# A change to a kernel

A Trainium2 kernel in raw Bass. Each change is traced through the code before it is run; then its result is given, and at the end why.

## The inputs

From the reference program:

~~~python
kernel_name = 'mk_gnn_preln_d1_gnn_r8_10062d'
_drawn_inputs = setup_inputs
def setup_inputs(seed: int=0):
    np.random.seed(seed)
    _w = jnp.asarray
    def _rec_inputs():
        import jax
        import jax.numpy as jnp
        _gk = jax.random.key(seed)
        x = -0.0003713 + 1 * jax.random.normal(jax.random.fold_in(_gk, 1), (6250, 256), jnp.float32)
        _s = jax.random.randint(jax.random.fold_in(_gk, 2), (50000,), 0, 6250, jnp.int32)
        _d = jax.random.randint(jax.random.fold_in(_gk, 3), (50000,), 0, 6250, jnp.int32)
        _loop = jnp.arange(6250, dtype=jnp.int32)
        src = jnp.concatenate([_s, _d, _loop])
        dst = jnp.concatenate([_d, _s, _loop])
        _o = jnp.argsort(dst, stable=True)
        src = src[_o]
        dst = dst[_o]
        edge_attr_96 = -4.21973e-05 + 0.999841 * jax.random.normal(jax.random.fold_in(_gk, 12), (106250, 96), jnp.float32)
        return (x, src, dst, edge_attr_96)
    x, src, dst, edge_attr_96 = _rec_inputs()
    def _L0_gnn_setup():
        import jax, jax.numpy as jnp
        import numpy as np
        N_NODES = 6250
        N_EDGES = 100000
        EDGE_F = 96
        NODE_F = 256
        GLOB_F = 64
        HIDDEN = 1024
        N_GRAPHS = 8
        MLP_IN = NODE_F + 3 * EDGE_F + GLOB_F
        key = jax.random.key(seed)
        ks = jax.random.split(key, 9)
        x = jax.random.normal(ks[0], (N_NODES, NODE_F), dtype=jnp.float32)
        edge_attr = jax.random.normal(ks[1], (N_EDGES, EDGE_F), dtype=jnp.float32)
        u = jax.random.normal(ks[2], (N_GRAPHS, GLOB_F), dtype=jnp.float32)
        W1 = jax.random.normal(ks[3], (MLP_IN, HIDDEN), dtype=jnp.float32) * (1.0 / np.sqrt(MLP_IN))
        b1 = jax.random.normal(ks[4], (HIDDEN,), dtype=jnp.float32) * 0.01
        W2 = jax.random.normal(ks[5], (HIDDEN, NODE_F), dtype=jnp.float32) * (1.0 / np.sqrt(HIDDEN))
        b2 = jax.random.normal(ks[6], (NODE_F,), dtype=jnp.float32) * 0.01
        edge_index = jax.random.randint(ks[7], (2, N_EDGES), 0, N_NODES, dtype=jnp.int64 if jax.config.jax_enable_x64 else jnp.int32)
        batch = jnp.sort(jax.random.randint(ks[8], (N_NODES,), 0, N_GRAPHS, dtype=jnp.int32))
        return {'x': x, 'edge_attr': edge_attr, 'u': u, 'W1': W1, 'b1': b1, 'W2': W2, 'b2': b2, 'edge_index': edge_index, 'batch': batch}
    _L0_gnn_all = _L0_gnn_setup()
    _L0_gnn_in = {k: v for k, v in _L0_gnn_all.items() if k in ('u', 'W1', 'b1', 'W2', 'b2')}
    del _L0_gnn_all
    return {'x': x, 'src': src, 'dst': dst, 'edge_attr_96': edge_attr_96, 'L0_gnn_u': _L0_gnn_in['u'], 'L0_gnn_W1': _L0_gnn_in['W1'], 'L0_gnn_b1': _L0_gnn_in['b1'], 'L0_gnn_W2': _L0_gnn_in['W2'], 'L0_gnn_b2': _L0_gnn_in['b2']}
def setup_inputs(seed=0):
    import zlib
    import numpy as np
    out = dict(_drawn_inputs(seed))
    spreads = {}
    factors = {'L0_gnn_b1': 8.0, 'L0_gnn_b2': 8.0}
    for name, (base, spread) in spreads.items():
        noise = np.random.default_rng([zlib.crc32(name.encode()), seed]).standard_normal(out[name].shape)
        drawn = base * np.exp(spread * noise) if base else spread * noise
        out[name] = jnp.asarray(drawn.astype(out[name].dtype))
    for name, factor in factors.items():
        out[name] = (out[name] * factor).astype(out[name].dtype)
    return out
~~~

## The kernel

This version passes the check below. Parts that the changes do not touch are left out, as marked.

~~~python
import itertools
import concourse.bass as bass
from concourse import mybir
P = 128
def gnn_block(nc, x, dst, edge, u, W1, b1, W2, b2, out):
    f32, f32r, i32, bf16 = mybir.dt.float32, mybir.dt.float32r, mybir.dt.int32, mybir.dt.bfloat16
    ALU, ACT, AX = mybir.AluOpType, mybir.ActivationFunctionType, mybir.AxisListType
    N, D = x.shape
    NE, F = edge.shape
    G = u.shape[1]
    H = W1.shape[1]
    HC = H // P
    K = D + 3 * F
    assert K + G == W1.shape[0]
    KC = K // P
    KR = K - KC * P
    CAT = KC * P + 3 * KR
    FMAX = 3.3895e38
    EPS = 1e-5
    PER = -(-N // P)
    TWICE = PER * P - N
    LOW = [2, 2, 5, 5, 8, 8, 9, 9, 10, 10, 10, 10, 10, 10, 11, 11, 12, 12, 12, 12, 13, 13, 13, 13, 14, 14, 14, 14, 15, 15, 15, 15,
           15, 15, 15, 15, 16, 16, 16, 16, 17, 17, 17, 17, 18, 18, 18, 18, 20]
    CAP = [15, 15, 15, 15, 16, 16, 17, 17, 17, 17, 17, 17, 18, 18, 19, 19, 19, 19, 19, 19, 20, 20, 20, 20, 21, 21, 21, 21, 22, 22,
           22, 22, 23, 23, 24, 24, 24, 24, 25, 25, 27, 27, 28, 28, 29, 31, 32, 35, 40]
    assert len(LOW) == len(CAP) == PER
    BATCHES = [[(4, 5)], [(6, 7)], [(8, 9), (44,)], [(10, 11), (45,)], [(12, 13), (46,)], [(14, 15), (47,)], [(16, 17), (48,)],
               [(18, 19), (42, 43)], [(20, 21), (40, 41)], [(22, 23), (38, 39)], [(24, 25), (36, 37)], [(26, 27), (34, 35)],
               [(28, 29), (32, 33)], [(0, 1), (2, 3)], [(30, 31)]]
    NB = len(BATCHES)
    NCH = NB * HC
    groups, tiles = [], []
    g_of, t_of = [], []
    for b, gs in enumerate(BATCHES):
        g_of.append(list(range(len(groups), len(groups) + len(gs))))
        t_of.append(list(range(len(tiles), len(tiles) + sum(len(g) for g in gs))))
        k = 0
        for g in gs:
            lo, hi = LOW[g[0]], CAP[g[0]]
            assert all(LOW[i] == lo and CAP[i] == hi for i in g) and list(g) == list(range(g[0], g[0] + len(g)))
            groups.append((g[0], len(g), lo, hi - lo, k, len(tiles)))
            tiles.extend(g)
            k += len(g)
    assert sorted(tiles) == list(range(PER)) and len(tiles) == PER
    NG = len(groups)
    assert all(len(gs) <= 2 for gs in BATCHES)
    ELL, ES = 56, 26
    assert all(n * (k1 + k2) <= ELL and n * k2 <= ES for _, n, k1, k2, _, _ in groups)
    MASKED = 4
    assert all(k2 <= k1 or a < MASKED for a, _, k1, k2, _, _ in groups)
    KM = max(k2 for _, _, _, k2, _, _ in groups)
    XS = 4
    WARM = 52
    def width(b):
        return len(t_of[b])
    def before_in_slot(b, k):
        older = [c for c in range(b) if width(c) > k]
        return t_of[older[-1]][k] if older else None
    SC = 850
    SR = NE // SC
    STEP = 50
    SPR = SC // STEP
    NS = NE // STEP
    assert SR * SC == NE and SR <= P and SPR * STEP == SC and NS * STEP == NE
    WIN = 21 * STEP
    MEAN = NE // N
    def part(q):
        w = 160 if q <= 8 else 232 if q <= 24 else 304
        return max(0, MEAN * q + STEP // 2 - w // 2), w
    assert max(sum(part(q)) for q in range(PER + 1)) <= WIN
    ON_ACT = list(range(1, 45, 2))
    ON_DVE = [q for q in range(PER + 1) if q not in ON_ACT]
    ROW = 250
    NROW = NE // ROW
    assert NROW * ROW == NE
    def sbuf(name, shape, dt=f32):
        return nc.alloc_sbuf_tensor(name, shape, dt)
# ... lines 78 to 91 left out
    SLOT = (ELL + ES) * F
    work = sbuf("work", [P, 2 * SLOT])
    ell = [work[:, i * SLOT:i * SLOT + ELL * F] for i in range(2)]
    es = [work[:, i * SLOT + ELL * F:(i + 1) * SLOT] for i in range(2)]
    mk = sbuf("mk", [P, PER, KM])
    mb = sbuf("mb", [P, MASKED, KM])
    nid, oidx, idx1, idx2 = (sbuf(n, [P, PER], i32) for n in ("nid", "oidx", "idx1", "idx2"))
    rc = sbuf("rc", [P, PER])
    ident = sbuf("ident", [P, P])
# ... lines 101 to 107 left out
    xrf = xr[:, :, :, :].rearrange("p s k d -> p (s k d)")
    sd = es[0][:, 0:SC + 1].bitcast(i32)
    sbad = es[0][:, SC + 1:2 * SC + 1]
    gcmp = catf[0:SR, 0:SPR * P // 2].bitcast(bf16).rearrange("p (r n) -> p r n", n=P)
    dw = xrf[:, 0:WIN].bitcast(i32)
    first_edges = groups[0][1] * (groups[0][2] + groups[0][3]) * F
    assert first_edges + 2 * H <= ELL * F
    raw1 = [t.rearrange("p (c h) -> p c h", h=H) for t in (ell[1][:, 0:2 * H], ell[0][:, first_edges:first_edges + 2 * H])]
    raw1r = hff[:, 0:H]
    raw2 = xrf[:, 2 * 4 * D:4 * 4 * D].rearrange("p (c d) -> p c d", d=D)
    assert HC * D == 2 * 4 * D and H == 2 * 4 * P
    w1u = es[1][0:G, 0:H]
    u0, b1c = sbuf("u0", [G, 1]), sbuf("b1c", [P, HC])
    junkd, junka = ([catf[:, a + 304 * i:a + 304 * (i + 1)] for i in range(2)] for a in (1216, 1824))
# ... lines 122 to 135 left out
    ki, ti_, bi_, di_ = (sbuf(n, [P, PER], i32) for n in ("ki", "ti", "bi", "di"))
    dg, ba, s2, ef, t1, last1, last2 = (sbuf(n, [P, PER]) for n in ("dg", "ba", "s2", "ef", "t1", "last1", "last2"))
    wiota = ident
    nodeT = work[:, SLOT:SLOT + N]
    eT = work[:, SLOT + N:SLOT + N + ROW]
    gdst = work[0:1, SLOT + N + ROW:SLOT + N + 2 * ROW].bitcast(i32)
    assert N + 2 * ROW <= SLOT
    def psum(name, shape):
        return nc.alloc_psum_tensor(name, shape, f32)
    l1ps = [psum(f"l1ps{i}", [P, 4 * P]) for i in range(2)]
    yps = [psum(f"yps{i}", [P, 2 * D]) for i in range(4)]
    tps, tpr = psum("tps", [P, 4 * P]), psum("tpr", [P, 4 * P])
    S = nc.alloc_semaphore
    consts, seam_free = S("consts"), S("seam_free")
    sd_in, seam_in, dstp_in, w1a_in, w1b_in, w1r_in, w2_in, c_in, win_in = (S(n) for n in
        ("sd_in", "seam_in", "dstp_in", "w1a_in", "w1b_in", "w1r_in", "w2_in", "c_in", "win_in"))
    coarse, counted, row_ready = S("coarse"), S("counted"), S("row_ready")
    thr_ready, act_counts, dve_counts = S("thr_ready"), S("act_counts"), S("dve_counts")
    w_hi, w_pool, bias_ps, bias_set = S("w_hi"), S("w_pool"), S("bias_ps"), S("bias_set")
    e_step, warm_up, ident_ready, low_ps, low_out = (S(n) for n in ("e_step", "warm_up", "ident_ready", "low_ps", "low_out"))
    idx_ready, mask_ready, bad_ready, bad_ps, bad_step, flag_ready = (S(n) for n in
        ("idx_ready", "mask_ready", "bad_ready", "bad_ps", "bad_step", "flag_ready"))
    dve_step, dve_turn, mb_step, t1_step = S("dve_step"), S("dve_turn"), S("mb_step"), S("t1_step")
    x_in = [S(f"x_in{i}") for i in range(XS)]
    stored = [S(f"stored{i}") for i in range(XS)]
    ell_in = [S(f"ell_in{i}") for i in range(2)]
    masked, tree_done = S("masked"), S("tree_done")
    var_ready, std_ready, ln_done = S("var_ready"), S("std_ready"), S("ln_done")
    h_done, outs_done, over_done, trans_done = S("h_done"), S("outs_done"), S("over_done"), S("trans_done")
    hiT_done, loT_done, rem_hi, rem_lo = S("hiT_done"), S("loT_done"), S("rem_hi"), S("rem_lo")
    l1_done, hi_done, lo_done, l2_done = S("l1_done"), S("hi_done"), S("lo_done"), S("l2_done")
    xb_done, evac_done = S("xb_done"), S("evac_done")
    g_in, g_used, g_upd, g_done, g_out, gt_in, gt_used = (S(n) for n in
        ("g_in", "g_used", "g_upd", "g_done", "g_out", "gt_in", "gt_used"))
    dstp = nc.dram_tensor("dstp", [NS + WIN // STEP, STEP], i32, kind="Internal").ap()
    gsum = nc.dram_tensor("gsum", [N, F], f32, kind="Internal").ap()
    gmax = nc.dram_tensor("gmax", [N, F], f32, kind="Internal").ap()
    gcnt = nc.dram_tensor("gcnt", [N, 1], f32, kind="Internal").ap()
    dst_row = dst.rearrange("(r c) -> r c", c=ROW)
    dst_sd = dst.rearrange("(r c) -> r c", c=SC)
    XUSES = [[b for b in range(NB) if b % XS == i] for i in range(XS)]
    def xs_count(b):
        return 16 * sum(width(c) for c in range(b + 1) if c % XS == b % XS)
    def ell_count(g):
        return 32 * sum(groups[c][1] for c in range(g + 1) if c % 2 == g % 2)
    def evac_count(b, bank=1):
        return sum((width(c) + 1) // 2 for c in range(b)) + min(bank + 1, (width(b) + 1) // 2)
    def ybank(b, j):
        return yps[b % 2 * 2 + j // 2]
    def ks(j):
        return slice(j * P, (j + 1) * P)
    LOWS = [(raw1[1][:, c, a:a + 4 * P], w1h[:, 2 + c, a:a + 4 * P], w1l[:, 2 + c, a:a + 4 * P], slice(0, P), 1) for c in range(2) for a in (0, 4 * P)]
    LOWS += [(raw1r[0:3 * KR, a:a + 4 * P], w1r[:, a:a + 4 * P], w1r[KR:2 * KR, a:a + 4 * P], slice(KR, 2 * KR), 2) for a in (0, 4 * P)]
    LOWS += [(raw2[:, c:c + 2, :], w2h[:, c:c + 2, :], w2l[:, c:c + 2, :], slice(0, P), 3) for c in range(0, HC, 2)]
    W1_LOWS = 4
    def low_bank(i):
        return (l1ps[0], l1ps[1], yps[1], yps[2])[i % 4]
    EARLY = 8
    assert max(BATCHES[0][0] + BATCHES[1][0]) < EARLY and min(BATCHES[0][0] + BATCHES[1][0]) >= MASKED
    assert width(0) == width(1) == 2 and len(groups) > 2 and g_of[1] == [1]
    def trans_at(b, k):
        return HC - 1 if b == 1 else (3, 4, 6, 7)[k]
    def trans_bank(b, k):
        return yps[2 + b] if b < 2 and k == 1 else tps
    with nc.Block() as block:
        @block.sync
        def _(sp):
            sp.dma_start(sd[0:SR, 0:SC], dst_sd).then_inc(sd_in, 16)
            sp.wait_ge(seam_free, 2)
            sp.dma_start(dstp[0:NS, :], dst.rearrange("(r c) -> r c", c=STEP)).then_inc(dstp_in, 16)
            sp.dma_start(dstp[NS:NS + WIN // STEP, :], tail[:, :]).then_inc(dstp_in, 16)
            sp.dma_start(sd[0:SR - 1, SC:SC + 1], dst_sd[1:SR, 0:1], allow_slow_non_contiguous=True).then_inc(seam_in, 16)
            sp.wait_ge(win_in, 16)
# ... lines 209 to 219 left out
            with sp.If(general > 0):
                sp.wait_ge(bias_ps, 1)
                for p, gout in enumerate((gsum, gmax)):
                    with sp.Fori(0, NROW) as r:
                        sp.wait_ge(g_used, r + (p * NROW + 1))
                        sp.dma_start(gdst, dst_row[bass.ds(r, 1), :]).then_inc(g_in, 16)
                        sp.dma_start(eT[0:F, :], edge[bass.ds(r * ROW, ROW), :].rearrange("e f -> f e"), allow_slow_non_contiguous=True).then_inc(g_in, 16)
                    sp.wait_ge(g_done, p + 1)
                    sp.dma_start(gout.rearrange("n f -> f n"), nodeT[0:F, :], allow_slow_non_contiguous=True).then_inc(g_out, 16)
# ... lines 229 to 232 left out
        def _(pool):
# ... lines 234 to 246 left out
            pool.iota(trow[:, :], pattern=[[1, PER]], base=127 * 2048 * 64, channel_multiplier=0, **kw)
            pool.iota(iotak[:, :], pattern=[[1, KM]], base=0, channel_multiplier=0, **kw)
            for row, table in ((lowrow, LOW), (caprow, CAP)):
                for v in sorted(set(table)):
                    a = table.index(v)
                    pool.memset(row[:, a:a + table.count(v)], float(v))
            pool.memset(ones_f[:, :], 1.0)
            pool.memset(bad[:, :], 0.0).then_inc(consts, 1)
            pool.wait_ge(row_ready, 1)
            pool.wait_ge(dstp_in, 32)
            pool.indirect_dma_start(out=dw[:, :], out_offset=None, in_=dstp,
                                    in_offset=bass.IndirectOffsetOnAxis(ap=rowi[:, 0:1], axis=0)).then_inc(win_in, 16)
            pool.wait_ge(w1a_in, 16)
            pool.tensor_copy(w1h[:, 0:2, :], raw1[0]).then_inc(w_pool, 1)
            pool.wait_ge(w_pool, 1)
            pool.tensor_tensor(out=w1l[:, 0:2, :], in0=raw1[0], in1=w1h[:, 0:2, :], op=ALU.subtract).then_inc(w_pool, 1)
            def gather_x(b, ks_):
                if b >= XS and ks_[0] == 0:
                    pool.wait_ge(stored[b % XS], xs_count(b - XS))
                for k in ks_:
                    i = tiles[t_of[b][k]]
                    pool.indirect_dma_start(out=xr[:, b % XS, k, :], out_offset=None, in_=x,
                                            in_offset=bass.IndirectOffsetOnAxis(ap=nid[:, i:i + 1], axis=0)).then_inc(x_in[b % XS], 16)
            def gather_edges(g, idx, lo, kk):
                a, n, k1, k2, _, _ = groups[g]
                for j in range(n):
                    at = (j * (k1 + k2) + lo) * F
                    pool.indirect_dma_start(out=ell[g % 2][:, at:at + kk * F], out_offset=None, in_=edge,
                                            in_offset=bass.IndirectOffsetOnAxis(ap=idx[:, a + j:a + j + 1], axis=0)).then_inc(ell_in[g % 2], 16)
            def gather_group(g):
                _, _, k1, k2, _, _ = groups[g]
                if g >= 2:
                    pool.wait_ge(tree_done, g - 1)
                gather_edges(g, idx1, 0, k1)
                gather_edges(g, idx2, k1, k2)
            def scatter(b):
                for k, t in enumerate(t_of[b]):
                    i = tiles[t]
                    pool.wait_ge(evac_done, evac_count(b, k // 2))
                    pool.indirect_dma_start(out=out, out_offset=bass.IndirectOffsetOnAxis(ap=oidx[:, i:i + 1], axis=0),
                                            in_=xr[:, b % XS, k, :], in_offset=None,
                                            bounds_check=N - 1, oob_is_err=False).then_inc(stored[b % XS], 16)
            pool.wait_ge(idx_ready, 1)
            gather_x(0, [0])
            pool.wait_ge(idx_ready, 2)
            gather_edges(0, idx1, 0, groups[0][2])
            pool.wait_ge(idx_ready, 3)
            gather_edges(0, idx2, groups[0][2], groups[0][3])
            gather_x(0, list(range(1, width(0))))
            pool.wait_ge(flag_ready, 1)
            general = pool.value_load(flag[0:1, 0:1], min_val=0, max_val=1)
            def gather_general(g):
                a, n, _, _, _, _ = groups[g]
                with pool.If(general > 0):
                    pool.wait_ge(g_out, 48)
                    pool.wait_ge(gt_used, g)
                    for j in range(n):
                        for lo, size, rows in ((0, F, gsum), (F, F, gmax), (2 * F, 1, gcnt)):
                            pool.indirect_dma_start(out=gst[:, j, lo:lo + size], out_offset=None, in_=rows,
                                                    in_offset=bass.IndirectOffsetOnAxis(ap=nid[:, a + j:a + j + 1], axis=0)).then_inc(gt_in, 16)
            gather_general(0)
            pool.wait_ge(w_pool, 2)
            gather_group(1)
            for s in range(-1, NB + 1):
                if s + 2 < NB:
                    if s == 0:
                        pool.wait_ge(low_ps, len(LOWS))
                    gather_x(s + 2, list(range(width(s + 2))))
                for i, g in enumerate(g_of[s + 1] if s + 1 < NB else []):
                    if g + 1 < NG:
                        gather_general(g + 1)
                    if g == 0:
                        pool.wait_ge(idx_ready, 6)
                        pool.wait_ge(low_ps, W1_LOWS)
                    if g + 2 < NG:
                        gather_group(g + 2)
                    if i == 0 and s >= 1:
                        scatter(s - 1)
                if s + 1 >= NB:
                    scatter(s - 1)
            for i in range(XS):
                pool.wait_ge(stored[i], xs_count(XUSES[i][-1]))
        @block.scalar
        def _(act):
            act.wait_ge(consts, 2)
            act.activation(warm[:, 0:1], pid[:, :], ACT.Sign)
            act.wait_ge(ident_ready, 1)
            act.activation(negid[:, :], ident[:, :], ACT.Copy, scale=-1.0).then_inc(ident_ready, 1)
            act.wait_ge(thr_ready, 1)
            act.wait_ge(win_in, 16)
            for i, q in enumerate(ON_ACT):
                lo, w = part(q)
                act.wait_ge(act_counts, max(i - 1, 0))
                act.activation(junka[i % 2][:, 0:w], dw[:, lo:lo + w], ACT.Sign, bias=thrh[:, q:q + 1], scale=-1.0,
                               accum_out=cnt[:, q:q + 1]).then_inc(act_counts, 1)
            act.wait_ge(w1b_in, 16)
# ... lines 343 to 348 left out
            for i, (_, _, low, rows, _) in enumerate(LOWS):
                act.wait_ge(low_ps, i + 1)
                ps = low_bank(i)[rows, :]
                act.activation(low, ps if len(low.shape) == 2 else ps.rearrange("p (c d) -> p c d", d=D), ACT.Copy).then_inc(low_out, 1)
            def root(b):
                n = width(b)
                act.wait_ge(var_ready, b + 1)
                act.activation(sd_[:, b % 2, 0:n], ve[:, b % 2, 0:n], ACT.Sqrt).then_inc(std_ready, 1)
            def mask(g, piece=0, pieces=1):
                a, n, k1, k2, _, _ = groups[g]
                if g == 1 and piece == 0:
                    act.wait_ge(bias_ps, 1)
                if g <= 2:
                    act.wait_ge(mask_ready, g)
                if piece == 0:
                    act.wait_ge(ell_in[g % 2], ell_count(g))
                for at in range(n * k2 * piece // pieces, n * k2 * (piece + 1) // pieces):
                    j, e = at // k2, at % k2
                    src = (j * (k1 + k2) + k1 + e) * F
                    last = act.activation(es[g % 2][:, at * F:(at + 1) * F], ell[g % 2][:, src:src + F], ACT.Copy, scale=mk[:, a + j, e:e + 1])
                if piece == pieces - 1:
                    last.then_inc(masked, 1)
            def relu(C):
                cols = width(C // HC) * P
                m = C % HC
                act.wait_ge(l1_done, C + 1)
                act.wait_ge(lo_done, max(C - 1, 0))
                act.activation(hf[C % 2][:, 0:cols], l1ps[C % 2][:, 0:cols], ACT.Relu, bias=b1e[:, m:m + 1])
                act.wait_ge(l2_done, max(C - 2, 0))
                act.activation(hh[C % 3][:, 0:cols], l1ps[C % 2][:, 0:cols], ACT.Relu, bias=b1e[:, m:m + 1]).then_inc(hi_done, 1)
            def norm(b, k):
                old = before_in_slot(b, k)
                if k == 0:
                    act.wait_ge(ln_done, b + 1)
                    if b:
                        act.wait_ge(xb_done, b)
                if old is not None:
                    act.wait_ge(trans_done, old + 1)
                act.activation(cat[:, k, 0:D], xr[:, b % XS, k, :], ACT.Relu, bias=off[:, b % 2, k:k + 1], scale=rs[:, b % 2, k:k + 1]).then_inc(h_done, 1)
            def means(g):
                a, n, _, _, k, t = groups[g]
                act.wait_ge(tree_done, g + 1)
                for j in range(n):
                    c, sc = cat[:, k + j, :], rc[:, a + j:a + j + 1]
                    act.activation(c[:, D + 2 * F:KC * P], c[:, D:D + F - KR], ACT.Copy, scale=sc)
                    act.activation(c[:, KC * P:CAT].rearrange("p (r k) -> p r k", k=KR), c[:, None, D + F - KR:D + F].broadcast_to([P, 3, KR]),
                                   ACT.Copy, scale=sc).then_inc(outs_done, 1)
            def in_hi(b, k):
                act.wait_ge(trans_done, t_of[b][k] + 1)
                if k == 0 and b >= 2:
                    act.wait_ge(l1_done, (b - 1) * HC)
                act.activation(inh[b % 2][:, :, ks(k)], trans_bank(b, k)[:, :].rearrange("p (c n) -> p c n", n=P), ACT.Copy).then_inc(hiT_done, 1)
            def rem_in_hi(b):
                n = width(b)
                act.wait_ge(trans_done, t_of[b][-1] + 1)
                act.activation(inr[b % 2][:, 0:n * P], tpr[0:3 * KR, 0:n * P], ACT.Copy).then_inc(rem_hi, 1)
            def groups_in(b):
                return g_of[b] if b < NB else []
            def in_high(b, k):
                if b < NB and k < width(b):
                    in_hi(b, k)
                    if k == width(b) - 1:
                        rem_in_hi(b)
# ... lines 412 to 437 left out
            mask(3, 0, 2)
            for s in range(1, NB):
                b = s + 1
                n, gs, ahead = width(b) if b < NB else 0, groups_in(b), groups_in(b + 1)
                for m in range(HC):
                    if m == 1:
                        for k in range(min(n, 1)):
                            norm(b, k)
                    if m == 2:
                        for k in range(1, min(n, 2)):
                            norm(b, k)
                    if m == 3 and n:
# ... lines 450 to 472 left out
        def _(pe):
# ... lines 474 to 479 left out
            def lows(i):
                raw, high, _, rows, ready = LOWS[i]
                n = raw.shape[0]
                pe.wait_ge(w_hi, ready)
                if i >= 4:
                    pe.wait_ge(low_out, i - 3)
                pe.matmul(low_bank(i)[0:n, :], ident[0:n, 0:n], raw, start=True, stop=False)
                pe.matmul(low_bank(i)[0:n, :], negid[0:n, 0:n], high, start=False, stop=True).then_inc(low_ps, 1)
# ... lines 488 to 497 left out
            def transposes(b, k):
# ... lines 499 to 503 left out
                if t >= 2 or trans_bank(b, k) is tps and t:
                    pe.wait_ge(loT_done, t if trans_bank(b, k) is tps else t_of[b][0])
                for c in range(KC):
                    pe.transpose(trans_bank(b, k)[:, ks(c)], cat[:, k, ks(c)], ident[:, :])
# ... lines 508 to 530 left out
            def layer2(C):
# ... lines 532 to 537 left out
                for j in range(n):
                    for wt in (w2h, w2l):
                        pe.matmul(ybank(b, j)[:, j % 2 * D:(j % 2 + 1) * D], hh[C % 3][:, ks(j)], wt[:, m, :],
                                  start=(m == 0 and j % 2 == 0 and wt is w2h), stop=False, skip_group_check=True)
                pe.wait_ge(lo_done, C + 1)
                for j in range(n):
# ... lines 544 to 553 left out
            for C in range(NCH):
# ... lines 555 to 560 left out
                if C >= 2 and m:
                    layer2(C - 2)
                for k in range(width(s + 1) if s + 1 < NB else 0):
                    if trans_at(s + 1, k) == m:
                        transposes(s + 1, k)
# ... lines 566 to 568 left out
        def _(dve):
            V = dve
# ... lines 571 to 583 left out
            dve.wait_ge(counted, 1)
            V.tensor_scalar(out=rowi[:, :], in0=tps[:, 0:1], scalar1=-1.0, scalar2=0.0, op0=ALU.add, op1=ALU.max).then_inc(row_ready, 1)
            V.tensor_scalar(out=rowf[:, :], in0=tps[:, 0:1], scalar1=-1.0, scalar2=0.0, op0=ALU.add, op1=ALU.max).then_inc(dve_step, 1)
            dve.wait_ge(dve_step, next(step))
            V.tensor_scalar(out=wstart[:, :], in0=rowf[:, :], scalar1=float(STEP), scalar2=None, op0=ALU.mult)
            dve.wait_ge(consts, 3)
            V.tensor_scalar(out=lorow[:, :], in0=lorow[:, :], scalar1=0.0, scalar2=None, op0=ALU.max).then_inc(e_step, 1)
            V.tensor_tensor(out=t1[:, :], in0=lowrow[:, :], in1=caprow[:, :], op=ALU.subtract).then_inc(t1_step, 1)
            V.tensor_scalar(out=last1[:, :], in0=lowrow[:, :], scalar1=-1.0, scalar2=float(NE), op0=ALU.mult, op1=ALU.add)
# ... lines 593 to 599 left out
            dve.wait_ge(dve_step, next(step))
            V.tensor_reduce(out=bad[0:SR, 1:2], in_=sbad[0:SR, :], axis=AX.X, op=ALU.max)
            dve.wait_ge(win_in, 16)
            for i, q in enumerate(ON_DVE):
                lo, w = part(q)
                dve.wait_ge(dve_counts, max(i - 1, 0))
                V.tensor_scalar(out=junkd[i % 2][:, 0:w], in0=dw[:, lo:lo + w], scalar1=thr[:, q:q + 1], scalar2=0.0, op0=ALU.is_lt, op1=ALU.add,
                                accum_out=cnt[:, q:q + 1]).then_inc(dve_counts, 1)
            dve.wait_ge(dve_counts, len(ON_DVE))
# ... lines 609 to 617 left out
            dve.wait_ge(dve_step, next(step))
            V.tensor_scalar(out=dg[:, :], in0=dg[:, :], scalar1=0.0, scalar2=127.0, op0=ALU.max, op1=ALU.min).then_inc(dve_step, 1)
            dve.wait_ge(dve_step, next(step))
            V.scalar_tensor_tensor(out=key[:, :], in0=dg[:, :], scalar=-2048.0 * 64.0, in1=key[:, :], op0=ALU.mult, op1=ALU.add).then_inc(dve_step, 1)
            V.tensor_scalar(out=basep[:, :], in0=thr[:, 0:1], scalar1=0.0, scalar2=None, op0=ALU.add)
            dve.wait_ge(dve_step, next(step))
            def order(r):
                V.max(out=top[:, r * 8:(r + 1) * 8], in_=key[:, :]).then_inc(dve_step, 1)
                dve.wait_ge(dve_step, next(step))
            def without(r):
                V.match_replace(out=key[:, :], in_to_replace=top[:, r * 8:(r + 1) * 8], in_values=key[:, :], imm_value=-1.0).then_inc(dve_step, 1)
                dve.wait_ge(dve_step, next(step))
            def indices(i):
# ... lines 631 to 640 left out
                V.tensor_tensor(out=ef[:, i], in0=ba[:, i], in1=dg[:, i], op=ALU.add).then_inc(dve_step, 1)
                V.tensor_tensor(out=idx1[:, i], in0=ba[:, i], in1=last1[:, i], op=ALU.min).then_inc(idx_ready, 1)
                dve.wait_ge(dve_step, next(step))
                V.tensor_tensor(out=s2[:, i], in0=ef[:, i], in1=t1[:, i], op=ALU.add).then_inc(dve_step, 1)
                dve.wait_ge(dve_step, next(step))
                V.tensor_scalar(out=s2[:, i], in0=s2[:, i], scalar1=0.0, scalar2=None, op0=ALU.max).then_inc(dve_step, 1)
                dve.wait_ge(dve_step, next(step))
                V.tensor_tensor(out=idx2[:, i], in0=s2[:, i], in1=last2[:, i], op=ALU.min).then_inc(idx_ready, 1)
                V.tensor_tensor(out=t1[:, i], in0=ba[:, i], in1=lowrow[:, i], op=ALU.add).then_inc(dve_step, 1)
                dve.wait_ge(dve_step, next(step))
            def overlap(i):
                w = i.stop - i.start
                return V.tensor_tensor(out=mk[:, i, :], in0=iotak[:, None, :].broadcast_to([P, w, KM]), in1=t1[:, i, None].broadcast_to([P, w, KM]), op=ALU.is_ge)
            early, late = slice(0, EARLY), slice(EARLY, PER)
            order(0)
# ... lines 656 to 664 left out
            V.tensor_tensor(out=ef[:, :], in0=ef[:, :], in1=s2[:, :], op=ALU.subtract)
            V.tensor_scalar(out=rc[:, :], in0=dg[:, :], scalar1=1.0, scalar2=None, op0=ALU.max)
            V.tensor_tensor(out=badw[:, 0, :], in0=cnt[:, :], in1=wcrow[:, :], op=ALU.is_ge)
            first_low = next(q for q in range(PER + 1) if part(q)[0] > 0)
# ... lines 669 to 672 left out
            dve.wait_ge(bad_step, 1)
            V.tensor_reduce(out=bad[:, 0:1], in_=badw[:, :, :].rearrange("p a q -> p (a q)"), axis=AX.X, op=ALU.max).then_inc(bad_ready, 1)
            V.reciprocal(rc[:, :], rc[:, :])
            overlap(slice(0, MASKED)).then_inc(mb_step, 1)
# ... lines 677 to 679 left out
            dve.wait_ge(dve_step, next(step))
            V.tensor_tensor(out=bad[0:1, 0:1], in0=bad[0:1, 0:1], in1=bad[0:1, 1:2], op=ALU.add).then_inc(dve_step, 1)
            dve.wait_ge(dve_step, next(step))
            V.tensor_scalar(out=flag[:, :], in0=bad[0:1, 0:1], scalar1=0.5, scalar2=None, op0=ALU.is_gt).then_inc(flag_ready, 1)
            dve.wait_ge(flag_ready, 1)
            general = dve.value_load(flag[0:1, 0:1], min_val=0, max_val=1)
            with dve.If(general > 0):
                dve.wait_ge(w_pool, 2)
                dve.wait_ge(bias_ps, 1)
                V.memset(eT[F:F + 1, :], 1.0).then_inc(g_upd, 1)
                for p, (rows_, first, op) in enumerate(((F + 1, 0.0, ALU.add), (F, -FMAX, ALU.max))):
                    if p:
                        dve.wait_ge(g_out, 32)
                    V.memset(nodeT[0:rows_, :], first).then_inc(g_upd, 1)
                    with dve.Fori(0, NROW) as r:
                        dve.wait_ge(g_in, r * 32 + (p * NROW * 32 + 32))
                        V.sem_inc(dve_turn, 1)
                        with dve.Fori(0, ROW) as j:
                            n = dve.value_load(gdst[0:1, bass.ds(j, 1)], min_val=0, max_val=N - 1)
                            V.drain()
                            V.tensor_tensor(out=nodeT[0:rows_, bass.ds(n, 1)], in0=nodeT[0:rows_, bass.ds(n, 1)], in1=eT[0:rows_, bass.ds(j, 1)], op=op)
                        V.drain()
                        V.sem_inc(g_used, 1)
                    V.sem_inc(g_done, 1)
                dve.wait_ge(g_out, 48)
            def slots(buf, n, per, lo, hi):
                return buf[:, 0:n * per * F].rearrange("p (n e) -> p n e", n=n)[:, :, lo * F:hi * F]
            def tree_head(g):
                a, n, k1, k2, _, _ = groups[g]
                e, s = ell[g % 2], es[g % 2]
                if g == 0:
                    dve.wait_ge(ell_in[0], ell_count(0))
                    V.tensor_tensor(out=s[:, 0:n * k2 * F].rearrange("p (n e f) -> p n e f", n=n, f=F),
                                    in0=e[:, 0:n * (k1 + k2) * F].rearrange("p (n e f) -> p n e f", n=n, f=F)[:, :, k1:k1 + k2, :],
                                    in1=mk[:, a:a + n, 0:k2, None].broadcast_to([P, n, k2, F]), op=ALU.mult).then_inc(dve_step, 1)
                    dve.wait_ge(dve_step, next(step))
                else:
                    dve.wait_ge(masked, g)
                for lo in range(0, k1, k2):
                    w = min(k2, k1 - lo)
                    if lo:
                        dve.wait_ge(dve_step, next(step))
                    V.tensor_tensor(out=slots(s, n, k2, 0, w), in0=slots(s, n, k2, 0, w), in1=slots(e, n, k1 + k2, lo, lo + w), op=ALU.add).then_inc(dve_step, 1)
                dve.wait_ge(dve_step, next(step))
                if k2 > k1:
                    for j in range(n):
                        w2 = e[:, (j * (k1 + k2) + k1) * F:(j + 1) * (k1 + k2) * F].rearrange("p (e f) -> p e f", f=F)
                        V.tensor_tensor(out=w2, in0=w2, in1=mb[:, a + j, 0:k2, None].broadcast_to([P, k2, F]), op=ALU.min).then_inc(dve_step, 1)
                        dve.wait_ge(dve_step, next(step))
            def halve(out_, buf, n, per, size, op):
                h = size - size // 2
                return V.tensor_tensor(out=slots(buf, n, per, 0, size // 2) if out_ is None else out_, in0=slots(buf, n, per, 0, size // 2),
                                       in1=slots(buf, n, per, h, size), op=op)
            def tree_mid(g):
                a, n, k1, k2, _, _ = groups[g]
                halve(None, ell[g % 2], n, k1 + k2, k1 + k2, ALU.max)
                halve(None, es[g % 2], n, k2, k2, ALU.add).then_inc(dve_step, 1)
                dve.wait_ge(dve_step, next(step))
            def tree_tail(g):
                a, n, k1, k2, k, t = groups[g]
                b = next(c for c in range(NB) if g in g_of[c])
                mx, sm = k1 + k2 - (k1 + k2) // 2, k2 - k2 // 2
                old = [before_in_slot(b, k + j) for j in range(n)]
                while mx > 1 or sm > 1:
                    if mx == 2 or sm == 2:
                        for o in old:
                            if o is not None:
                                dve.wait_ge(trans_done, o + 1)
                    if sm > 1:
                        last = halve(cat[:, k:k + n, D:D + F] if sm == 2 else None, es[g % 2], n, k2, sm, ALU.add)
                        sm -= sm // 2
                    if mx > 1:
                        last = halve(cat[:, k:k + n, D + F:D + 2 * F] if mx == 2 else None, ell[g % 2], n, k1 + k2, mx, ALU.max)
                        mx -= mx // 2
                    if mx > 1 or sm > 1:
                        last.then_inc(dve_step, 1)
                        dve.wait_ge(dve_step, next(step))
                last.then_inc(tree_done, 1)
                with dve.If(general > 0):
                    dve.wait_ge(outs_done, t + n)
                    dve.wait_ge(gt_in, 48 * (t + n))
                    dve.wait_ge(tree_done, g + 1)
                    V.sem_inc(dve_turn, 1)
                    for j in range(n):
                        c, st = cat[:, k + j, :], gst[:, j, :]
                        V.tensor_copy(c[:, D:D + F], st[:, 0:F])
                        V.tensor_scalar(out=r2[:, 0, 0:1], in0=st[:, 2 * F:2 * F + 1], scalar1=1.0, scalar2=None, op0=ALU.min)
                        V.tensor_scalar(out=r2[:, 0, 1:2], in0=st[:, 2 * F:2 * F + 1], scalar1=1.0, scalar2=None, op0=ALU.max)
                        V.drain()
                        V.reciprocal(r2[:, 0, 2:3], r2[:, 0, 1:2])
                        V.drain()
                        V.tensor_scalar(out=c[:, D + F:D + 2 * F], in0=st[:, F:2 * F], scalar1=r2[:, 0, 0:1], scalar2=None, op0=ALU.mult)
                        V.tensor_scalar(out=c[:, D + 2 * F:KC * P], in0=st[:, 0:F - KR], scalar1=r2[:, 0, 2:3], scalar2=None, op0=ALU.mult)
                        V.tensor_scalar(out=c[:, KC * P:CAT].rearrange("p (r k) -> p r k", k=KR), in0=st[:, None, F - KR:F].broadcast_to([P, 3, KR]),
                                        scalar1=r2[:, 0, 2:3], scalar2=None, op0=ALU.mult)
                        V.drain()
                    V.sem_inc(gt_used, 1)
                V.sem_inc(over_done, 1)
            def moments(b):
                n = width(b)
                dve.wait_ge(x_in[b % XS], xs_count(b))
                for k in range(n):
                    last = V.bn_stats(out=stats[:, k, :], in_=xr[:, b % XS, k, :])
                last.then_inc(dve_step, 1)
                dve.wait_ge(dve_step, next(step))
                for k in range(n):
                    last = V.bn_aggr(out=mv[:, b % 2, k, :], in_=stats[:, k, :])
                last.then_inc(dve_step, 1)
                dve.wait_ge(dve_step, next(step))
                V.tensor_scalar(out=ve[:, b % 2, 0:n], in0=mv[:, b % 2, 0:n, 1], scalar1=EPS, scalar2=None, op0=ALU.add).then_inc(var_ready, 1)
            def scales(b):
# ... lines 791 to 802 left out
                V.scalar_tensor_tensor(out=off[:, p, 0:n], in0=mv[:, p, 0:n, 0], scalar=-1.0, in1=rs[:, p, 0:n], op0=ALU.mult, op1=ALU.mult).then_inc(ln_done, 1)
            def lo(C):
                cols = width(C // HC) * P
                dve.wait_ge(hi_done, C + 1)
                if C >= 3:
                    dve.wait_ge(l2_done, C - 2)
                V.tensor_tensor(out=hl[C % 3][:, 0:cols], in0=hf[C % 2][:, 0:cols], in1=hh[C % 3][:, 0:cols], op=ALU.subtract).then_inc(lo_done, 1)
            def in_lo(b, k):
                dve.wait_ge(hiT_done, t_of[b][k] + 1)
                V.tensor_tensor(out=inl[b % 2][:, :, ks(k)], in0=trans_bank(b, k)[:, :].rearrange("p (c n) -> p c n", n=P), in1=inh[b % 2][:, :, ks(k)], op=ALU.subtract).then_inc(loT_done, 1)
            def rem_in_lo(b):
                n = width(b)
                dve.wait_ge(rem_hi, b + 1)
                V.tensor_tensor(out=inr[b % 2][2 * KR:3 * KR, 0:n * P], in0=tpr[2 * KR:3 * KR, 0:n * P], in1=inr[b % 2][2 * KR:3 * KR, 0:n * P], op=ALU.subtract).then_inc(rem_lo, 1)
            def residual(b):
                n = width(b)
                dve.wait_ge(h_done, t_of[b][-1] + 1)
                for j in range(0, n, 2):
                    w = min(2, n - j)
                    last = V.tensor_tensor(out=xr[:, b % XS, j:j + w, :], in0=xr[:, b % XS, j:j + w, :], in1=cat[:, j:j + w, 0:D], op=ALU.add)
                last.then_inc(dve_step, 1)
                dve.wait_ge(dve_step, next(step))
                for j in range(0, n, 2):
                    w = min(2, n - j)
                    last = V.tensor_tensor(out=xr[:, b % XS, j:j + w, :], in0=xr[:, b % XS, j:j + w, :], in1=b2b[:, None, :].broadcast_to([P, w, D]), op=ALU.add)
                last.then_inc(xb_done, 1)
            def output(b):
                n = width(b)
                dve.wait_ge(l2_done, (b + 1) * HC)
                dve.wait_ge(xb_done, b + 1)
                for j in range(0, n, 2):
                    w = min(2, n - j)
                    V.tensor_tensor(out=xr[:, b % XS, j:j + w, :], in0=ybank(b, j)[:, 0:w * D].rearrange("p (j d) -> p j d", d=D),
                                    in1=xr[:, b % XS, j:j + w, :], op=ALU.add).then_inc(evac_done, 1)
            def in_low(b, k):
                if b < NB and k < width(b):
                    in_lo(b, k)
                    if k == width(b) - 1:
                        rem_in_lo(b)
            tree_head(0)
            V.sem_inc(warm_up, 1)
            moments(0)
# ... lines 845 to 854 left out
            moments(1)
            lo(0)
            tree_head(1)
            lo(1)
            tree_mid(1)
            lo(2)
            residual(0)
            scales(1)
            lo(3)
            tree_tail(1)
            lo(4)
            V.tensor_scalar(out=oidx[:, :], in0=ti_[:, :], scalar1=lim[:, 0:1], scalar2=8192.0, op0=ALU.is_lt, op1=ALU.mult).then_inc(dve_step, 1)
            dve.wait_ge(mb_step, 3)
# ... lines 868 to 871 left out
            V.tensor_scalar(out=mb[:, :, :], in0=mb[:, :, :], scalar1=FMAX, scalar2=None, op0=ALU.mult)
            lo(5)
            lo(6)
            lo(7)
            in_low(1, 0)
            in_low(1, 1)
            moments(2)
            residual(1)
            lo(8)
            scales(2)
            tree_head(2)
            for s in range(1, NB + 1):
                b = s + 1
                n, gs = (width(b), g_of[b]) if b < NB else (0, [])
                for m in range(HC):
                    if m == 0:
                        in_low(s, 3)
                    if HC < s * HC + m - 1 < NCH:
                        lo(s * HC + m - 1)
                    if m == 0 and n:
                        tree_mid(gs[0])
                    if m == 1 and n:
                        tree_tail(gs[0])
                    if m == 2:
                        output(s - 1)
                        if len(gs) > 1:
                            tree_head(gs[1])
                    if m == 3 and len(gs) > 1:
                        tree_mid(gs[1])
# ... lines 901 to 915 left out
_INS = ["x", "dst", "edge_attr_96", "L0_gnn_u", "L0_gnn_W1", "L0_gnn_b1", "L0_gnn_W2", "L0_gnn_b2"]
def kernel(**inputs):
# ... lines 918 to 923 left out
    for name in _INS:
        a = _np.ascontiguousarray(inputs[name])
        arrays[f"in_{name}"] = a
        args.append(nc.dram_tensor(f"in_{name}", a.shape, _mybir.dt.from_np(a.dtype), kind="ExternalInput").ap())
    shape = inputs["x"].shape
    args.append(nc.dram_tensor("out_y", shape, _mybir.dt.float32, kind="ExternalOutput").ap())
# ... lines 930 to 933 left out
~~~

## The check

Each version is built for the chip and then run in the instruction-level simulator with its race detector on. The run must end, and the outputs must be finite and agree with the reference within bounds. A version can fail by a data race, a semaphore race, a deadlock, NaN or inf, wrong values, a read of memory that it has not written, or a refusal by the build. The simulator fills memory that was never written with NaN and refuses most reads of bytes that still belong to an earlier tile. The race detector takes semaphore waits and drains, with what follows from them, as order. Queue order serves between TensorE's matmuls and transposes, except in the row-tile case below; on another engine it does not order a compute instruction's write after an earlier compute instruction's read, whatever the distance. It also counts as data races, when nothing orders them, two engines on one PSUM bank and 32-partition quadrant, reads included; two matmuls from different row tiles of one tiling mode into one bank and quadrant; and two Pool instructions in which different Q7 cores both read or both write the same 16 partitions, the cores being counted from each operand's start partition. A wait on an engine's compute instruction covers its earlier compute instructions. Most reads of SBUF or PSUM bytes last written under another tensor's name are refused, padding included.

## Change 1, to the kernel above

~~~diff
--- before.py
+++ after.py
@@ -271,7 +271,7 @@
                 a, n, k1, k2, _, _ = groups[g]
                 for j in range(n):
                     at = (j * (k1 + k2) + lo) * F
-                    pool.indirect_dma_start(out=ell[g % 2][:, at:at + kk * F], out_offset=None, in_=edge,
+                    pool.indirect_dma_start(out=ell[g % 2][:, at:at + kk * F], out_offset=None, in_=edge, compute_op=ALU.add,
                                             in_offset=bass.IndirectOffsetOnAxis(ap=idx[:, a + j:a + j + 1], axis=0)).then_inc(ell_in[g % 2], 16)
             def gather_group(g):
                 _, _, k1, k2, _, _ = groups[g]
~~~

### Trace

1. The single hunk adds `compute_op=ALU.add` to the `indirect_dma_start` in `gather_edges`. It touches the destination `ell[g % 2][:, at:at + kk * F]` (a view of `work`), the source `edge`, the indices `idx1` and `idx2`, and the semaphore `ell_in[g % 2]`. Shapes, counts and waits stay as they were.

2. Is the operand legal? The Trainium skill, "DMA: Bandwidth & Descriptors", states that per-element accumulate is possible only on the GpSimd (SWDGE) queue. The call is `pool.indirect_dma_start`, with no transpose and f32 on both sides. The engine rule is met. The builder's own checks on an accumulating gather are not among the printed lines.

3. What changes in the access? The same skill page states that an accumulating DMA reads its destination and writes it later. Each gather now computes `ell = ell + edge rows`. The old bytes of `ell` become a new read, so their writer has to be found.

4. Layout: `SLOT = (56 + 26) * 96 = 7872` floats. `ell[0]` is `work[:, 0:5376]`, `es[0]` is `work[:, 5376:7872]`, `ell[1]` is `work[:, 7872:13248]`.

5. First trip, g = 0. `BATCHES[0] = [(4, 5)]`, so a = 4, n = 2, k1 = `LOW[4]` = 8, k2 = `CAP[4]` − 8 = 16 − 8 = 8. `gather_edges(0, idx1, 0, 8)` targets columns 0:768 for j = 0 and 1536:2304 for j = 1. `gather_edges(0, idx2, 8, 8)` targets 768:1536 and 2304:3072. Together they cover 0:3072, which matches `first_edges = 2 * 16 * 96 = 3072`.

6. Who writes `work[:, 0:3072]` before that gather? The printed aliases of `work` are:
   - `sd` and `sbad` in `es[0]`, from column 5376 up.
   - `raw1[1] = ell[0][:, first_edges:first_edges + 2 * H]`, columns 3072:5120, placed just past the first gather.
   - `raw1[0]`, `w1u`, `nodeT`, `eT` and `gdst`, all at `SLOT` = 7872 or above.

   None reaches 0:3072. The printed memsets go to `lowrow`, `caprow`, `ones_f`, `bad`, `eT` and `nodeT`. The passing version overwrote the range before any read and had no need to clear it. Some lines of the Pool, sync and vector blocks are left out and are not guessed at. On the printed lines, the first gather reads bytes that nothing has written.

7. Is that gather reached on every schedule? It follows `pool.wait_ge(idx_ready, 2)` and stands outside any `If`. The waits before it are unchanged, so it always runs. It also precedes `tree_head(0)`, which waits on `ell_in[0]` ≥ `ell_count(0)` = 32 × 2 = 64. The four gathers give 4 × 16 = 64, so the semaphore count agrees.

8. Effect downstream if that read were let through. Unwritten memory holds NaN, and NaN plus an edge value is NaN. `tree_head(0)` multiplies `e` by `mk` into `es[0]` and adds the first k1 slots. `tree_tail(0)` writes the sum into `cat[:, k:k + n, D:D + F]`. If the later reads were let through too, the NaN would then pass through the transposes and both layers into `out`. All of this comes after the read in step 6.

9. Second trip, g = 1. Group (6, 7) has k1 = 9 and k2 = 8, so it covers 2 × 17 × 96 = 3264 columns of `ell[1]`. Columns 0:2048 hold `raw1[0]`, raw W1 values. Columns 2048:3264 have no printed writer outside the `general` branch. Part of the range gets weights added to the edges and the rest is another unwritten read.

10. Middle and last trips. For g = 2, `gather_group` waits on `tree_done` ≥ 1 and then adds onto what group 0's tree left in `ell[0]`, including the in-place maxima from `halve`. The last group, (30, 31), adds onto the residue of the group two before it. Nothing clears the buffer between uses, so the sums and maxima are wrong even if the memory starts finite.

11. Does the new read race? Within one group the ranges at `(j * (k1 + k2) + lo) * F` are disjoint, so no two gathers in flight share bytes. For g = 1, `pool.wait_ge(w_pool, 2)` follows `w1a_in` and both Pool reads of `raw1[0]`. For g ≥ 2, the wait `tree_done` ≥ g − 1 covers the DVE's last writes to that buffer. For g = 2, `low_ps` ≥ `W1_LOWS` covers the TensorE reads of `raw1[1]`. These waits, which ordered the old write, also order the new read.

12. Ranking, as a forecast. The read of never-written `ell[0][:, 0:768]` by the first accumulating gather is certain on every schedule and comes first. NaN in `es[0]`, `cat` and the output follows from it, and would be the reported fault only if the DMA's destination read goes unrefused. Wrong values from stale residue come later still. The version should fail at the first edge gather by reading unwritten memory.

Verdict before the run: it reads memory that it has not written, or goes out of bounds (chance of passing: 2 in 100).

### Result

The version read memory that it had not written, or went out of bounds.

~~~text
RuntimeError: Attempt to read data for sbuf tensor work (id: 28) accessed memory that's uninitialized
~~~

## Trying a fix

Step 6 found it: the bytes of `work` in the message are likely `ell[0][:, 0:768]`, read by group 0's first accumulating gather. Steps 9 and 10 find the same gap in later groups, so `gather_edges`, common to all, must zero each destination and wait before its DMA.

~~~diff
--- before.py
+++ after.py
@@ -161,4 +161,5 @@
     ell_in = [S(f"ell_in{i}") for i in range(2)]
     masked, tree_done = S("masked"), S("tree_done")
+    ell_clear, clears = S("ell_clear"), itertools.count(1)
     var_ready, std_ready, ln_done = S("var_ready"), S("std_ready"), S("ln_done")
     h_done, outs_done, over_done, trans_done = S("h_done"), S("outs_done"), S("over_done"), S("trans_done")
@@ -272,4 +273,6 @@
                 for j in range(n):
                     at = (j * (k1 + k2) + lo) * F
+                    pool.memset(ell[g % 2][:, at:at + kk * F], 0.0).then_inc(ell_clear, 1)
+                    pool.wait_ge(ell_clear, next(clears))
                     pool.indirect_dma_start(out=ell[g % 2][:, at:at + kk * F], out_offset=None, in_=edge, compute_op=ALU.add,
                                             in_offset=bass.IndirectOffsetOnAxis(ap=idx[:, a + j:a + j + 1], axis=0)).then_inc(ell_in[g % 2], 16)
~~~

Every accumulate now adds edge rows to zeros written and waited for on Pool, so neither unwritten bytes nor residue remain. The memsets follow the waits that ordered the old writes: `w_pool`, `low_ps`, `tree_done`. Each `ell_clear` count is awaited before the next increment, so no semaphore race or deadlock should arise, and `ell_in` totals stay unchanged. The remaining risk is one more semaphore and a builder or simulator rule for accumulating gathers; both look small. Chance of passing: 87 in 100.

The patched version passed the check.

The run confirms that zeroing each destination and waiting on `ell_clear` clears the refusal and leaves the outputs within bounds; the patched version was not run on a chip. The patch cures the fault and keeps the accumulate, though adding to zeros yields what the plain copy wrote. It gives up issuing a group's gathers back to back, as each now waits for its memset. One clear of the group's whole range and one wait, before its first gather, should also serve (not run).

## Why change 1 failed

The Trainium skill, "DMA: Bandwidth & Descriptors", states that an accumulating DMA reads its destination and writes it later. Before the change each edge gather was a plain copy that only overwrote its columns, so neither unwritten bytes nor tree residue mattered.

A chip would be harmed too (not run): the edge rows would be added onto whatever SBUF held, and in later groups onto W1 values and what earlier groups' trees left.

The trace in hindsight. Step 6 decided it, on the read that step 3 had pointed out. It rested partly on left-out lines of the sync, Pool and vector blocks. The message confirms that unwritten bytes of `work` were read, without naming the columns or the instruction. Step 10 is too narrow about the residue: group 2 covers 2 × 17 × 96 = 3264 columns and group 0 only 3072, so columns 3072:3264 of `ell[0]` still held W1 values from `raw1[1]`. The last group, (30, 31), covers 4224 columns and the group two before it, (0, 1), only 2880, so the rest was residue of an older group.

The result settles two doubts: the builder accepts an accumulating gather (step 2), and the simulator refuses the destination read before NaN spreads (steps 8 and 12). The second fault of steps 9 and 10, adding onto W1 values and tree residue, was not run alone; the patched version closes it too, since `gather_edges` zeroes the destination for every group.

To carry over. When `compute_op=ALU.add` is added to a DMA, treat its destination as a new input: find who writes those exact columns before the first trip, and what the previous user leaves in the slot on later trips.
